# A change to a kernel

A Trainium2 kernel in Tile for eight cores. Each change is traced through the code before it is run; then its result is given, and at the end why.

## The inputs

From the reference program:

~~~python
kernel_name = 'mk_seq_postln_d1_jaxref_r8_615207'
_drawn_inputs = setup_float32
def setup_float32(seed: int=0):
    np.random.seed(seed)
    _w = jnp.asarray
    def _L0_attn_setup():
        import jax, jax.numpy as jnp
        import numpy as np
        from jax import lax
        D_MODEL = 128
        N_HEADS = 8
        D_HEAD = 64
        D_INNER = N_HEADS * D_HEAD
        B, T = (4, 512)
        LN_EPS = 1e-05
        NORM_EPS = 1e-12
        key = jax.random.key(0)
        ks = jax.random.split(key, 6)
        s_proj = (2.0 / (D_MODEL + D_INNER)) ** 0.5
        x = jax.random.normal(ks[0], (B, T, D_MODEL), jnp.float32)
        Wq = jax.random.normal(ks[1], (D_MODEL, D_INNER), jnp.float32) * s_proj
        Wk = jax.random.normal(ks[2], (D_MODEL, D_INNER), jnp.float32) * s_proj
        Wv = jax.random.normal(ks[3], (D_MODEL, D_INNER), jnp.float32) * s_proj
        Wa = jax.random.normal(ks[4], (D_MODEL, D_INNER), jnp.float32) * s_proj
        ba = jnp.full((D_INNER,), 3.0, jnp.float32)
        Wo = jax.random.normal(ks[5], (D_INNER, D_MODEL), jnp.float32) * s_proj
        gamma = jnp.ones((D_MODEL,), jnp.float32)
        beta = jnp.zeros((D_MODEL,), jnp.float32)
        return {'x': x, 'Wq': Wq, 'Wk': Wk, 'Wv': Wv, 'Wa': Wa, 'ba': ba, 'Wo': Wo, 'gamma': gamma, 'beta': beta}
    _L0_attn_in = _L0_attn_setup()
    def _L0_ffn_setup():
        import jax, jax.numpy as jnp
        import numpy as np
        H = 128
        F = 512
        E = 8
        K = 2
        B, S = (2, 128)
        key = jax.random.key(0)
        k0, k1, k2, k3, k4 = jax.random.split(key, 5)
        s = 0.02
        x = jax.random.normal(k0, (B, S, H), dtype=jnp.float32)
        Wr = jax.random.normal(k1, (E, H), dtype=jnp.float32) * s
        W1 = jax.random.normal(k2, (E, H, F), dtype=jnp.float32) * s
        W3 = jax.random.normal(k3, (E, H, F), dtype=jnp.float32) * s
        W2 = jax.random.normal(k4, (E, F, H), dtype=jnp.float32) * s
        return {'x': x, 'Wr': Wr, 'W1': W1, 'W2': W2, 'W3': W3}
    _L0_ffn_in = _L0_ffn_setup()
    _d = {'L0_attn_x': _L0_attn_in['x'], 'L0_attn_Wq': _L0_attn_in['Wq'], 'L0_attn_Wk': _L0_attn_in['Wk'], 'L0_attn_Wv': _L0_attn_in['Wv'], 'L0_attn_Wa': _L0_attn_in['Wa'], 'L0_attn_ba': _L0_attn_in['ba'], 'L0_attn_Wo': _L0_attn_in['Wo'], 'L0_attn_gamma': _L0_attn_in['gamma'], 'L0_attn_beta': _L0_attn_in['beta'], 'L0_ffn_Wr': _L0_ffn_in['Wr'], 'L0_ffn_W1': _L0_ffn_in['W1'], 'L0_ffn_W2': _L0_ffn_in['W2'], 'L0_ffn_W3': _L0_ffn_in['W3']}
    _x0 = _d['L0_attn_x']
    _d['L0_attn_x'] = jax.random.normal(jax.random.fold_in(jax.random.key(0), 1), (16, 256, 128), dtype=_x0.dtype)
    del _x0
    return _d
def setup_float32(seed=0):
    import zlib
    import numpy as np
    out = dict(_drawn_inputs(seed))
    spreads = {'L0_attn_ba': (3.0, 0.2), 'L0_attn_gamma': (1.0, 0.2), 'L0_attn_beta': (0.0, 0.1)}
    factors = {'L0_ffn_Wr': 7.781, 'L0_ffn_W1': 6.858, 'L0_ffn_W2': 6.834, 'L0_ffn_W3': 6.823}
    for name, (base, spread) in spreads.items():
        noise = np.random.default_rng([zlib.crc32(name.encode()), seed]).standard_normal(out[name].shape)
        drawn = base * np.exp(spread * noise) if base else spread * noise
        out[name] = jnp.asarray(drawn.astype(out[name].dtype))
    for name, factor in factors.items():
        out[name] = (out[name] * factor).astype(out[name].dtype)
    return out
def setup_inputs():
    return {k: jnp.asarray(v).astype(jnp.bfloat16) for k, v in setup_float32(0).items()}
~~~

## The kernel

This version passes the check below. Lines that stand in the diff are not repeated here, as marked.

~~~python
import numpy as np
import concourse.bass as bass
import concourse.tile as tile
from concourse import mybir
F32 = mybir.dt.float32
F32R = mybir.dt.float32r
F16 = mybir.dt.float16
BF = mybir.dt.bfloat16
ALU = mybir.AluOpType
ACTF = mybir.ActivationFunctionType
LN2 = 0.6931471805599453
def input_shard_spec():
    return {"L0_attn_x": (("core_a", "core_b", "hbm"), None, None)}
def _consts():
    p = np.arange(128)[:, None]
    f = np.arange(128)[None, :]
    ident = (p == f).astype(np.float32)
    cmask = (f >= p).astype(np.float32)
    m0 = -(p > f).astype(np.float32)
    m1 = (p <= f).astype(np.float32)
# ... lines 21 to 26 stand in the diff
    x = ins["L0_attn_x"]
    V, S, G, T, Y = nc.vector, nc.scalar, nc.gpsimd, nc.tensor, nc.sync
    c16n = _consts()
    import ml_dtypes
    c16d = nc.inline_tensor(c16n.astype(ml_dtypes.bfloat16))
# ... lines 32 to 65 stand in the diff
        ba = cp.tile([128, 512], BF, name="ba")
        V.memset(ba[:].bitcast(mybir.dt.uint32), 0)
        Y.dma_start(out=ba[0:1, :], in_=ins["L0_attn_ba"][:].rearrange("(o f) -> o f", o=1))
        wr = cp.tile([8, 128], BF, name="wr")
        Y.dma_start(out=wr[:], in_=ins["L0_ffn_Wr"][:, :])
        wts = {}
        for n in ("Wa", "Wk", "Wv", "Wq"):
            wts[n] = cp.tile([128, 512], F32R, name=n)
            G.dma_start(out=wts[n][:], in_=ins["L0_attn_" + n][:, :])
        wa, wk, wq, wv = (wts[n] for n in ("Wa", "Wk", "Wq", "Wv"))
        wo = cp.tile([128, 4, 128], F32R, name="wo")
        last = G.dma_start(out=wo[:], in_=ins["L0_attn_Wo"][:, :].rearrange("(i p) d -> p i d", p=128))
        w1 = cp.tile([128, 8, 512], BF, name="w1")
        w3 = cp.tile([128, 8, 512], BF, name="w3")
        w2 = cp.tile([128, 8, 4, 128], BF, name="w2")
        with tc.issue_after(last.ins):
            for h in range(2):
                e2 = slice(4 * h, 4 * h + 4)
                G.dma_start(out=w1[:, e2, :], in_=ins["L0_ffn_W1"][e2, :, :].rearrange("e p f -> p e f"))
                G.dma_start(out=w3[:, e2, :], in_=ins["L0_ffn_W3"][e2, :, :].rearrange("e p f -> p e f"))
                G.dma_start(out=w2[:, e2, :, :], in_=ins["L0_ffn_W2"][e2, :, :].rearrange("e (p c) d -> p e c d", c=4))
        identb, row0 = c16[:, 0:128], c16[:, 128:256]
        cmask = c16[:, 512:640]
        hind = c16[:, 640:642]
        idf = cp.tile([128, 128], F32, name="idf")
        V.tensor_copy(idf[:], identb)
        identf = idf[:]
        eps = cp.tile([128, 1], F32, name="eps")
        V.memset(eps[:], 1e-5)
        c8 = cp.tile([128, 1], F32, name="c8")
# ... lines 96 to 344 stand in the diff
~~~

## The check

Each version is built for the chip and then run in the instruction-level simulator with its race detector on. The run must end, and the outputs must be finite and agree with the reference within bounds. A version can fail by a data race, a semaphore race, a deadlock, NaN or inf, wrong values, a read of memory that it has not written, or a refusal by the build. The simulator fills memory that was never written with NaN and refuses most reads of bytes that still belong to an earlier tile. Tile gives a tile its slot at its first write; tiles of one tag take their slots in the order in which the code first writes them, while other ready work may be reordered; a deadlock over slots is found when the kernel is built.

## Change 1, to the kernel above

~~~diff
--- before.py
+++ after.py
@@ -21,6 +21,58 @@
     row0 = np.broadcast_to(p == 0, (128, 128)).astype(np.float32)
     hind = np.stack([(p[:, 0] < 64), (p[:, 0] >= 64)], axis=1).astype(np.float32)
     return np.concatenate([ident, row0, m0, m1, cmask, hind], axis=1)
+class _Op:
+    __slots__ = ("eng", "cost", "fn", "deps", "new", "use", "prio", "end", "succ", "pad")
+class _Plan:
+    LAT = {("PE", "PE"): 0.0, ("DVE", "DVE"): 0.13, ("ACT", "ACT"): 0.13, ("POOL", "POOL"): 0.1}
+    def __init__(self):
+        self.ops, self.users = [], {}
+    def add(self, eng, cost, fn, *deps, new=(), use=(), base=0.0, pad=None):
+        o = _Op()
+        o.eng, o.cost, o.fn, o.new, o.use, o.prio, o.pad = eng, cost, fn, list(new), list(use), base, pad
+        o.deps = [d for d in deps if d is not None]
+        o.end, o.succ = None, []
+        for d in o.deps:
+            d.succ.append(o)
+        for t in o.new + o.use:
+            self.users.setdefault(t, []).append(o)
+        self.ops.append(o)
+        return o
+    def order(self, nbanks, slack=0.12, start=0.0):
+        for o in reversed(self.ops):
+            o.prio = o.cost + max([o.prio] + [q.prio + 0.12 for q in o.succ])
+        free = {"PE": start, "ACT": start, "DVE": start, "POOL": start}
+        bank_at = [0.0] * nbanks
+        holder = [None] * nbanks
+        where, todo, out = {}, list(self.ops), []
+        while todo:
+            for k in range(nbanks):
+                t = holder[k]
+                if t is not None and all(u.end is not None for u in self.users[t]):
+                    bank_at[k], holder[k] = max(u.end for u in self.users[t]) + 0.12, None
+            avail = sorted((bank_at[k], k) for k in range(nbanks) if holder[k] is None)
+            cand = []
+            for o in todo:
+                if any(d.end is None for d in o.deps) or len(o.new) > len(avail):
+                    continue
+                est = max([free[o.eng]] + [d.end + self.LAT.get((d.eng, o.eng), 0.12) for d in o.deps])
+                if o.new:
+                    est = max(est, avail[len(o.new) - 1][0])
+                cand.append((est, o))
+            best = {}
+            for est, o in cand:
+                best[o.eng] = min(best.get(o.eng, 1e9), est)
+            eng = min(best, key=best.get)
+            est, o = max(((e, o) for e, o in cand if o.eng == eng and e <= best[eng] + slack), key=lambda c: (c[1].prio, -c[0]))
+            gap = est - free[eng]
+            for n, t in enumerate(o.new):
+                k = avail[n][1]
+                where[t], holder[k] = k, t
+            free[eng] = o.end = est + o.cost
+            todo.remove(o)
+            out.append((est, len(out), o, gap))
+        out.sort(key=lambda r: (r[0], r[1]))
+        return out, where
 def kernel(tc, ins, outs):
     nc = tc.nc
     out = outs[0]
@@ -32,34 +84,14 @@
     with (
         tc.sbuf_pool(name="const", bufs=1) as cp,
         tc.sbuf_pool(name="work", bufs=1) as wp,
-        tc.sbuf_pool(name="rot", bufs=3) as rp,
-        tc.psum_pool(name="psA", bufs=4) as pA,
-        tc.psum_pool(name="psB", bufs=3) as pB,
-        tc.psum_pool(name="psC", bufs=1) as pC,
+        tc.sbuf_pool(name="rot", bufs=6) as rp,
+        tc.psum_pool(name="ps", bufs=1) as pp,
     ):
-        act_seen = {6: [], 18: []}
-        act_load = {}
-        def act(tbl, *a, **k):
-            r = S.activation(*a, **k)
-            if tbl in act_load:
-                tc.add_manual_dep(r.ins, act_load[tbl].ins.name,
-                                  mybir.DependencyInfo(mybir.DependencyClass.NoSync, mybir.DependencyReason.DATA),
-                                  reason="table")
-            act_seen[tbl].append(r)
-            return r
-        def load_table(tbl, name, after):
-            r = S.preload_act_table_set(name)
-            for q in act_seen.get(after, []):
-                tc.add_manual_dep(r.ins, q.ins.name,
-                                  mybir.DependencyInfo(mybir.DependencyClass.NoSync, mybir.DependencyReason.DATA),
-                                  reason="table")
-            act_load[tbl] = r
         xt = wp.tile([128, 4, 128], BF, name="xt")
         for b in range(2):
-            Y.dma_start(out=xt[:, 2 * b:2 * b + 2, :], in_=x[b, :, :].rearrange("(c p) d -> p c d", p=128))
+            Y.dma_start(out=xt[:, 2 * b:2 * b + 2, :], in_=x[b, :, :].rearrange("(p c) d -> p c d", c=2))
         c16 = cp.tile([128, 642], BF, name="c16")
         S.dma_start(out=c16[:], in_=c16d[:, :])
-        load_table(6, "natural_log_exp_and_others", None)
         gb = cp.tile([128, 2], BF, name="gb")
         Y.dma_start(out=gb[:, 0:1], in_=ins["L0_attn_gamma"][:].rearrange("(p o) -> p o", o=1))
         Y.dma_start(out=gb[:, 1:2], in_=ins["L0_attn_beta"][:].rearrange("(p o) -> p o", o=1))
@@ -96,249 +128,307 @@
         V.memset(c8[:], 8.0 * LN2)
         zt = cp.tile([128, 512], BF, name="zt")
         V.memset(zt[:].bitcast(mybir.dt.uint32), 0)
-        warm = pB.tile([128, 512], F32, name="warm", tag="B")
-        for _ in range(14):
-            T.matmul(warm[:], zt[:, 0:128], zt[:], start=True, stop=True)
         mcum = cp.tile([128, 2, 128], F16, name="mcum")
         V.tensor_copy(mcum[:].rearrange("p a b -> p (a b)"), c16[:, 256:512])
         gbf = cp.tile([128, 2], F32, name="gbf")
         V.tensor_copy(gbf[:], gb[:])
         wrT = cp.tile([128, 8], BF, name="wrT")
-        def newton_rsqrt(y, var, n):
-            v = rp.tile([128, n], F32, name="nv")
-            t = rp.tile([128, n], F32, name="nt")
-            V.tensor_scalar(v[:], var, 1e-5, None, ALU.add)
-            V.tensor_scalar(y[:].bitcast(mybir.dt.int32), v[:].bitcast(mybir.dt.int32), -0.5, 1597463007.0, ALU.mult, ALU.add)
-            for _ in range(3):
-                V.scalar_tensor_tensor(t[:], y[:], -0.5, y[:], ALU.mult, ALU.mult)
-                V.tensor_tensor(t[:], t[:], v[:], ALU.mult)
-                V.scalar_tensor_tensor(y[:], t[:], 1.5, y[:], ALU.add, ALU.mult)
+        id16 = cp.tile([128, 128], F16, name="id16")
+        V.tensor_copy(id16[:], identb)
         vz = []
         for b in range(2):
             t = wp.tile([128, 2, 4, 4, 64], F32R, name=f"vz{b}")
             (V if b == 0 else G).memset(t[:, :, :, 1:3, :].bitcast(F32), 0.0)
             vz.append(t)
-        st_all = {}
-        def stats(name, src, n=2):
-            st = rp.tile([128, n, 6], F32, name="st")
-            mv = rp.tile([128, n, 2], F32, name="mv")
-            rs = rp.tile([128, n], F32, name="rs")
-            for j in range(n):
-                V.bn_stats(st[:, j, :], src[:, j, :])
-            for j in range(n):
-                V.bn_aggr(mv[:, j, :], st[:, j, :])
-            if name == "l0":
-                act(6, rs[:], mv[:, :, 1], ACTF.Ln, bias=eps[:])
-                act(6, rs[:], rs[:], ACTF.Exp, scale=-0.5)
-            else:
-                newton_rsqrt(rs, mv[:, :, 1], n)
-            return mv, rs
-        D = [dict() for _ in range(2)]
-        def front(b):
-            d = D[b]
+        every = wp.tile([128, 2, 8, 256], BF, name="every")
+        mine = [wp.tile([128, 256], BF, name=f"mine{b}") for b in range(2)]
+        plan = _Plan()
+        add = plan.add
+        ps, sb = {}, {}
+        PE, ACT, DVE, POOL = "PE", "ACT", "DVE", "POOL"
+        def tile(name, shape, dt=F32, pool=None):
+            sb[name] = (pool or wp).tile(shape, dt, name=name)
+            return sb[name]
+        def pv(name, n, pat=None, **k):
+            ap = ps[name][:, 0:n]
+            return ap.rearrange(pat, **k) if pat else ap
+        cm = cmask.rearrange("p (o f) -> p o f", o=1).broadcast_to([128, 2, 128])
+        expset = []
+        def newton(y, v, t, src, dep, eng, e, cost):
+            d = add(eng, cost, lambda: e.tensor_scalar(v[:], src, 1e-5, None, ALU.add), dep)
+            d = add(eng, cost, lambda: e.tensor_scalar(y[:].bitcast(mybir.dt.int32), v[:].bitcast(mybir.dt.int32), -0.5, 1597463007.0, ALU.mult, ALU.add), d)
+            for _ in range(3):
+                d = add(eng, cost, lambda: e.tensor_tensor(t[:], y[:], y[:], ALU.mult), d)
+                d = add(eng, cost, lambda: e.tensor_tensor(t[:], t[:], v[:], ALU.mult), d)
+                d = add(eng, cost, lambda: e.tensor_scalar(t[:], t[:], -0.5, 1.5, ALU.mult, ALU.add), d)
+                d = add(eng, cost, lambda: e.tensor_tensor(y[:], y[:], t[:], ALU.mult), d)
+            return d
+        def stats(tag, src, dep, how, use=()):
+            st, mv, rs = tile("st" + tag, [128, 2, 6]), tile("mv" + tag, [128, 2, 2]), tile("rs" + tag, [128, 2])
+            ag = []
+            for j in range(2):
+                d = add(DVE, 0.2, lambda j=j: V.bn_stats(st[:, j, :], src(j)), dep, use=use)
+                ag.append(add(DVE, 0.08, lambda j=j: V.bn_aggr(mv[:, j, :], st[:, j, :]), d))
+            if how == "pool":
+                nv, nt = tile("nv" + tag, [128, 2]), tile("nt" + tag, [128, 2])
+                a = add(POOL, 0.05, lambda: None, *ag)
+                return mv, rs, newton(rs, nv, nt, mv[:, :, 1], a, POOL, G, 0.2)
+            d = add(ACT, 0.19, lambda: S.activation(rs[:], mv[:, :, 1], ACTF.Ln, bias=eps[:]), *ag, how)
+            d = add(ACT, 0.1, lambda: S.activation(rs[:], rs[:], ACTF.Exp, scale=-0.5), d)
+            return mv, rs, d
+        R = [dict() for _ in range(2)]
+        tab6 = add(ACT, 1.28, lambda: S.preload_act_table_set("natural_log_exp_and_others"))
+        def attention(b):
+            r = R[b]
             x_b = xt[:, 2 * b:2 * b + 2, :]
-            mv, rs = stats("l0", x_b)
-            xh = wp.tile([128, 2, 128], F32, name=f"xh{b}")
-            for j in range(2):
-                V.tensor_scalar(xh[:, j, :], x_b[:, j, :], mv[:, j, 0:1], rs[:, j:j + 1], ALU.subtract, ALU.mult)
-            xhT = pB.tile([128, 2, 128], F32, name="xhT", tag="B")
-            for j in range(2):
-                T.transpose(xhT[:, j, :], xh[:, j, :], identf)
-            xnT = wp.tile([128, 256], F32R, name=f"xnT{b}")
-            V.tensor_scalar(xnT[:], xhT[:].rearrange("p a b -> p (a b)"), gbf[:, 0:1], gbf[:, 1:2], ALU.mult, ALU.add)
-            sp = wp.tile([128, 2, 512], F16, name=f"sp{b}")
-            for j in range(2):
-                zp = pB.tile([128, 512], F32, name="zp", tag="B")
-                T.matmul(zp[:], row0, ba[:], start=True, stop=False)
-                T.matmul(zp[:], xnT[:, 128 * j:128 * (j + 1)], wa[:], start=False, stop=True)
-                u = rp.tile([128, 512], F32, name="u")
-                act(6, u[:], zp[:], ACTF.Exp, scale=-1.0)
-                V.tensor_scalar(u[:], u[:], 1e18, None, ALU.min)
-                act(6, sp[:, j, :], u[:], ACTF.Ln, bias=1.0)
-            kps = []
-            ss = pC.tile([128, 2, 8], F32, name="ss", tag="C")
+            mv, rs, d = stats(f"a{b}", lambda j: x_b[:, j, :], None, tab6)
+            expset.append(d)
+            xh = tile(f"xh{b}", [128, 2, 128])
+            xhT, xnT = f"xhT{b}", tile(f"xnT{b}", [128, 256], F32R)
+            tr = []
+            for j in range(2):
+                q = add(DVE, 0.26, lambda j=j: V.tensor_scalar(xh[:, j, :], x_b[:, j, :], mv[:, j, 0:1], rs[:, j:j + 1], ALU.subtract, ALU.mult), d)
+                tr.append(add(PE, 0.15, lambda j=j: T.transpose(pv(xhT, 256)[:, 128 * j:128 * (j + 1)], xh[:, j, :], identf), q,
+                              new=[xhT] if j == 0 else [], use=[xhT] if j else []))
+            xn = add(DVE, 0.45, lambda: V.tensor_scalar(xnT[:].rearrange("p (q j) -> p j q", j=2), pv(xhT, 256, "p (j q) -> p j q", j=2),
+                                                        gbf[:, 0:1], gbf[:, 1:2], ALU.mult, ALU.add), *tr, use=[xhT])
+            sp = tile(f"sp{b}", [128, 2, 512], F16)
+            spd = []
+            for j in range(2):
+                zt_ = f"z{b}{j}"
+                u = tile(f"u{b}{j}", [128, 512])
+                def zmm(j=j, zt_=zt_):
+                    T.matmul(pv(zt_, 512), row0, ba[:], start=True, stop=False)
+                    T.matmul(pv(zt_, 512), xnT[:, 128 * j:128 * (j + 1)], wa[:], start=False, stop=True)
+                z = add(PE, 0.53, zmm, xn, new=[zt_])
+                uu = add(ACT, 0.48, lambda u=u, zt_=zt_: S.activation(u[:], pv(zt_, 512), ACTF.Exp, scale=-1.0), z, tab6, use=[zt_])
+                spd.append(add(ACT, 0.52, lambda u=u, j=j: S.activation(sp[:, j, :], u[:], ACTF.Ln, bias=1.0), uu))
+            expset.extend(spd)
+            kh, qh = tile(f"kh{b}", [128, 4, 256], F32R), tile(f"qh{b}", [128, 4, 256], F32R)
+            ssn = f"ss{b}"
+            hat, ssd = [], []
             for ip in range(2):
-                kp = pA.tile([128, 2, 256], F32, name="kp", tag="A")
-                for k in range(2):
-                    i = 2 * ip + k
-                    T.matmul(kp[:, k, :], wk[:, 128 * i:128 * (i + 1)], xnT[:], start=True, stop=True)
-                kps.append(kp)
-                ksq = rp.tile([128, 2, 256], BF, name="ksq")
-                act(6, ksq[:], kp[:], ACTF.Square)
-                for k in range(2):
-                    i = 2 * ip + k
-                    for j in range(2):
-                        T.matmul(ss[:, j, 2 * i:2 * i + 2], ksq[:, k, 128 * j:128 * (j + 1)], hind, start=True, stop=True)
-            rn = wp.tile([128, 2, 8], F32, name=f"rn{b}")
-            V.tensor_scalar(rn[:], ss[:], 1e-24, None, ALU.max)
-            act(6, rn[:], rn[:], ACTF.Ln, scale=65536.0)
-            act(6, rn[:], rn[:], ACTF.Exp, scale=-0.5, bias=c8[:])
-            for j in range(2):
-                vp = pB.tile([128, 4, 2, 64], F32, name="vp", tag="B")
-                T.matmul(vp[:].rearrange("p a b c -> p (a b c)"), xnT[:, 128 * j:128 * (j + 1)], wv[:], start=True, stop=True)
-                V.tensor_tensor(vz[b][:, j, :, ::3, :], vp[:],
-                                rn[:, j, :].rearrange("p (i two o) -> p i two o", two=2, o=1).broadcast_to([128, 4, 2, 64]),
-                                ALU.mult)
-            kh = wp.tile([128, 4, 256], F32R, name=f"kh{b}")
-            qh = wp.tile([128, 4, 256], F32R, name=f"qh{b}")
-            for ip in range(2):
-                Pp = pB.tile([128, 2, 256], F32, name="Pp", tag="B")
-                for k in range(2):
-                    i = 2 * ip + k
-                    for j in range(2):
-                        T.matmul(Pp[:, k, 128 * j:128 * (j + 1)], sp[:, j, 128 * i:128 * (i + 1)], mcum[:, j, :], start=True, stop=True)
-                qp = pB.tile([128, 2, 256], F32, name="qp", tag="B")
-                for k in range(2):
-                    i = 2 * ip + k
-                    T.matmul(qp[:, k, :], wq[:, 128 * i:128 * (i + 1)], xnT[:], start=True, stop=True)
-                em = rp.tile([128, 2, 256], F32, name="em")
-                act(6, em[:], Pp[:], ACTF.Exp)
-                ep = rp.tile([128, 2, 256], F32, name="ep")
-                act(6, ep[:], Pp[:], ACTF.Exp, scale=-1.0)
                 isl = slice(2 * ip, 2 * ip + 2)
-                V.tensor_tensor(kh[:, isl, :], kps[ip][:], em[:], ALU.mult)
-                V.tensor_tensor(qh[:, isl, :], qp[:], ep[:], ALU.mult)
-            d.update(kh=kh, qh=qh)
-        def score(b):
-            d = D[b]
-            kh, qh = d["kh"], d["qh"]
-            at0 = wp.tile([128, 2, 4, 256], F32R, name=f"at0{b}")
-            at1 = wp.tile([128, 2, 4, 128], F32R, name=f"at1{b}")
-            cm = cmask.rearrange("p (o f) -> p o f", o=1)
-            s1 = [pB.tile([128, 4, 128], F32, name="s1", tag="B") for _ in range(2)]
-            for ip in range(2):
-                s0 = [pA.tile([128, 2, 256], F32, name="s0", tag="A") for _ in range(2)]
-                for k in range(2):
-                    i = 2 * ip + k
+                Pn, kn, qn = f"P{b}{ip}", f"k{b}{ip}", f"q{b}{ip}"
+                em, ep = tile(f"em{b}{ip}", [128, 2, 256]), tile(f"ep{b}{ip}", [128, 2, 256])
+                ksq = tile(f"ksq{b}{ip}", [128, 2, 256], BF)
+                def pmm(ip=ip, Pn=Pn):
+                    for k in range(2):
+                        i = 2 * ip + k
+                        for j in range(2):
+                            T.matmul(pv(Pn, 512)[:, 256 * k + 128 * j:256 * k + 128 * (j + 1)], sp[:, j, 128 * i:128 * (i + 1)], mcum[:, j, :], start=True, stop=True)
+                def kqmm(w, n, ip=ip):
+                    for k in range(2):
+                        i = 2 * ip + k
+                        T.matmul(pv(n, 512)[:, 256 * k:256 * (k + 1)], w[:, 128 * i:128 * (i + 1)], xnT[:], start=True, stop=True)
+                P = add(PE, 0.3, pmm, *spd, new=[Pn], pad=Pn)
+                e1 = add(ACT, 0.48, lambda em=em, Pn=Pn: S.activation(em[:].rearrange("p a b -> p (a b)"), pv(Pn, 512), ACTF.Exp), P, use=[Pn])
+                e2 = add(ACT, 0.48, lambda ep=ep, Pn=Pn: S.activation(ep[:].rearrange("p a b -> p (a b)"), pv(Pn, 512), ACTF.Exp, scale=-1.0), P, use=[Pn])
+                expset.extend([e1, e2])
+                K = add(PE, 0.27, lambda kn=kn, ip=ip: kqmm(wk, kn, ip), P, new=[kn], pad=kn)
+                Q = add(PE, 0.27, lambda qn=qn, ip=ip: kqmm(wq, qn, ip), P, e1, new=[qn], pad=qn)
+                sq = add(ACT, 0.48, lambda ksq=ksq, kn=kn: S.activation(ksq[:].rearrange("p a b -> p (a b)"), pv(kn, 512), ACTF.Square), K, use=[kn])
+                hk = add(DVE, 0.6, lambda isl=isl, kn=kn, em=em: V.tensor_tensor(kh[:, isl, :], pv(kn, 512, "p (a b) -> p a b", a=2), em[:], ALU.mult), K, e1, use=[kn])
+                hq = add(DVE, 0.6, lambda isl=isl, qn=qn, ep=ep: V.tensor_tensor(qh[:, isl, :], pv(qn, 512, "p (a b) -> p a b", a=2), ep[:], ALU.mult), Q, e2, use=[qn])
+                hat.append((hk, hq))
+                def ssmm(ip=ip, ksq=ksq):
+                    for k in range(2):
+                        i = 2 * ip + k
+                        for j in range(2):
+                            T.matmul(pv(ssn, 16)[:, 8 * j + 2 * i:8 * j + 2 * i + 2], ksq[:, k, 128 * j:128 * (j + 1)], hind, start=True, stop=True)
+                ssd.append(add(PE, 0.1, ssmm, sq, new=[ssn] if ip == 0 else [], use=[ssn] if ip else []))
+            rn = tile(f"rn{b}", [128, 2, 8])
+            d = add(DVE, 0.08, lambda: V.tensor_scalar(rn[:].rearrange("p a b -> p (a b)"), pv(ssn, 16), 1e-24, None, ALU.max), *ssd, use=[ssn])
+            d = add(ACT, 0.11, lambda: S.activation(rn[:], rn[:], ACTF.Ln, scale=65536.0), d)
+            rnd = add(ACT, 0.2, lambda: S.activation(rn[:], rn[:], ACTF.Exp, scale=-0.5, bias=c8[:]), d)
+            expset.append(rnd)
+            vzd = []
+            for j in range(2):
+                vn = f"v{b}{j}"
+                m = add(PE, 0.27, lambda j=j, vn=vn: T.matmul(pv(vn, 512), xnT[:, 128 * j:128 * (j + 1)], wv[:], start=True, stop=True), xn, ssd[1], new=[vn], pad=vn)
+                vzd.append(add(DVE, 0.6, lambda j=j, vn=vn: V.tensor_tensor(
+                    vz[b][:, j, :, ::3, :], pv(vn, 512, "p (i two d) -> p i two d", i=4, two=2),
+                    rn[:, j, :].rearrange("p (i two o) -> p i two o", two=2, o=1).broadcast_to([128, 4, 2, 64]), ALU.mult), m, rnd, use=[vn]))
+            at = tile(f"at{b}", [128, 4, 2, 3, 128], F32R)
+            oT = tile(f"oT{b}", [128, 4, 256], F32R)
+            ypn = f"yp{b}"
+            last = []
+            for i in range(4):
+                hk, hq = hat[i // 2]
+                sn = [f"s{b}{i}{par}" for par in range(2)]
+                def smm(i=i, sn=sn):
                     for par in range(2):
                         rows = slice(64 * par, 64 * par + 64)
-                        T.matmul(s0[par][:, k, :], kh[rows, i, 0:128], qh[rows, i, :], start=True, stop=True)
+                        T.matmul(pv(sn[par], 256), kh[rows, i, 0:128], qh[rows, i, :], start=True, stop=True)
                     for par in range(2):
                         rows = slice(64 * par, 64 * par + 64)
-                        T.matmul(s1[par][:, i, :], kh[rows, i, 128:256], qh[rows, i, 128:256], start=True, stop=True)
-                isl = slice(2 * ip, 2 * ip + 2)
+                        T.matmul(ps[sn[par]][:, 256:384], kh[rows, i, 128:256], qh[rows, i, 128:256], start=True, stop=True)
+                s = add(PE, 0.4, smm, hk, hq, new=sn, pad=sn[0])
+                ad = []
                 for par in range(2):
-                    V.tensor_tensor(at0[:, par, isl, 0:128], s0[par][:, :, 0:128], cm.broadcast_to([128, 2, 128]), ALU.mult)
-                    act(6, at0[:, par, isl, 128:256], s0[par][:, :, 128:256], ACTF.Copy)
-            for par in range(2):
-                V.tensor_tensor(at1[:, par, :, :], s1[par][:], cm.broadcast_to([128, 4, 128]), ALU.mult)
-            oT = wp.tile([128, 4, 256], F32R, name=f"oT{b}")
-            yp = pC.tile([128, 2, 128], F32, name="yp", tag="C")
-            for ip in range(2):
-                op = pA.tile([128, 2, 256], F32, name="op", tag="A")
-                first = True
-                for k in range(2):
-                    i = 2 * ip + k
+                    ad.append(add(ACT, 0.16, lambda i=i, par=par, sn=sn: S.activation(at[:, i, par, 1, :], ps[sn[par]][:, 128:256], ACTF.Copy), s, use=[sn[par]]))
+                    ad.append(add(DVE, 0.34, lambda i=i, par=par, sn=sn: V.tensor_tensor(
+                        at[:, i, par, 0::2, :], pv(sn[par], 384, "p (a b) -> p a b", a=3)[:, 0::2, :], cm, ALU.mult), s, use=[sn[par]]))
+                on = f"o{b}{i}"
+                def avmm(i=i, on=on):
                     for par in range(2):
-                        T.matmul(op[:, k, :], vz[b][:, 0, i, 2 * par:2 * par + 2, :].rearrange("p a b -> p (a b)"), at0[:, par, i, :],
-                                 start=first, stop=False, skip_group_check=True)
-                        first = False
+                        T.matmul(pv(on, 256), vz[b][:, 0, i, 2 * par:2 * par + 2, :].rearrange("p a b -> p (a b)"),
+                                 at[:, i, par, 0:2, :].rearrange("p a b -> p (a b)"), start=(par == 0), stop=False, skip_group_check=True)
                     for par in range(2):
-                        T.matmul(op[:, k, 128:256], vz[b][:, 1, i, 2 * par:2 * par + 2, :].rearrange("p a b -> p (a b)"), at1[:, par, i, :],
-                                 start=False, stop=True, skip_group_check=True)
-                act(6, oT[:, 2 * ip:2 * ip + 2, :], op[:], ACTF.Copy)
-                for k in range(2):
-                    i = 2 * ip + k
+                        T.matmul(ps[on][:, 128:256], vz[b][:, 1, i, 2 * par:2 * par + 2, :].rearrange("p a b -> p (a b)"),
+                                 at[:, i, par, 2, :], start=False, stop=True, skip_group_check=True)
+                a = add(PE, 0.53, avmm, *ad, *vzd, new=[on], pad=on)
+                o = add(ACT, 0.27, lambda i=i, on=on: S.activation(oT[:, i, :], pv(on, 256), ACTF.Copy), a, use=[on])
+                def proj(i=i):
                     for j in range(2):
-                        T.matmul(yp[:, j, :], oT[:, i, 128 * j:128 * (j + 1)], wo[:, i, :],
+                        T.matmul(pv(ypn, 256)[:, 128 * j:128 * (j + 1)], oT[:, i, j::2], wo[:, i, :],
                                  start=(i == 0 and j == 0), stop=(i == 3), skip_group_check=True)
-            y = wp.tile([128, 2, 128], F32, name=f"y{b}")
-            V.scalar_tensor_tensor(y[:], xt[:, 2 * b:2 * b + 2, :], 2.0, yp[:], ALU.mult, ALU.add)
-            mv, rs = stats("l1", y)
-            x1 = wp.tile([128, 2, 128], F32, name=f"x1{b}")
-            for j in range(2):
-                V.tensor_scalar(x1[:, j, :], y[:, j, :], mv[:, j, 0:1], rs[:, j:j + 1], ALU.subtract, ALU.mult)
-            xp = pB.tile([128, 256], F32, name="x1Tp", tag="B")
-            for j in range(2):
-                T.transpose(xp[:, 128 * j:128 * (j + 1)], x1[:, j, :], identf)
-            xhi = wp.tile([128, 256], BF, name=f"xhi{b}")
-            act(6, xhi[:], xp[:], ACTF.Copy)
-            xlo = wp.tile([128, 256], BF, name=f"xlo{b}")
-            V.tensor_tensor(xlo[:], xp[:], xhi[:], ALU.subtract)
-            d.update(xhi=xhi, xlo=xlo)
-        def router(b):
-            d = D[b]
-            xhi, xlo = d["xhi"], d["xlo"]
-            lgx = pC.tile([128, 512], F32, name="lgx", tag="C")
-            lgp = lgx[:, 0:16].rearrange("p (j e) -> p j e", j=2)
-            rsd = lgx[:, 256:512].rearrange("p (j h) -> p j h", j=2)
-            first = True
-            for j in range(2):
-                for part in (xhi, xlo):
-                    T.matmul(lgp[:, j, :], part[:, j::2], wrT[:], start=first, stop=part is xlo, skip_group_check=True)
-                    first = False
-                for part in (xhi, xlo):
-                    T.matmul(rsd[:, j, :], part[:, j::2], identb, start=False, stop=part is xlo, skip_group_check=True)
-            lg = wp.tile([128, 2, 8], F32, name=f"lg{b}")
-            V.tensor_copy(lg[:], lgp)
-            acc = wp.tile([128, 2, 128], F32, name=f"acc{b}")
-            V.tensor_copy(acc[:], rsd)
-            m8 = wp.tile([128, 2, 8], F32, name=f"m8{b}")
-            for j in range(2):
-                V.max(m8[:, j, :], lg[:, j, :])
-            th = wp.tile([128, 2, 1], F32, name=f"th{b}")
-            V.tensor_tensor(th[:], m8[:, :, 0:1], m8[:, :, 1:2], ALU.subtract)
-            act(18, th[:], th[:], ACTF.Tanh, scale=0.5)
-            g1 = wp.tile([128, 2, 8], F32, name=f"g1{b}")
-            V.tensor_tensor(g1[:], lg[:], m8[:, :, 0:1].broadcast_to([128, 2, 8]), ALU.is_ge)
-            g2 = wp.tile([128, 2, 8], F32, name=f"g2{b}")
-            V.tensor_tensor(g2[:], lg[:], m8[:, :, 1:2].broadcast_to([128, 2, 8]), ALU.is_ge)
-            w2nd = wp.tile([128, 2, 1], F32, name=f"w2nd{b}")
-            V.tensor_scalar(w2nd[:], th[:], -0.5, 0.5, ALU.mult, ALU.add)
-            V.tensor_tensor(g1[:], g1[:], th[:].broadcast_to([128, 2, 8]), ALU.mult)
-            V.tensor_tensor(g2[:], g2[:], w2nd[:].broadcast_to([128, 2, 8]), ALU.mult)
-            ww = wp.tile([128, 2, 8], F32, name=f"ww{b}")
-            V.tensor_tensor(ww[:], g1[:], g2[:], ALU.add)
-            d.update(ww=ww, acc=acc)
-        def moe(b, e):
-            d = D[b]
-            xhi, ww, acc = d["xhi"], d["ww"], d["acc"]
-            yp = pB.tile([128, 2, 128], F32, name="ye", tag="B")
-            first = True
-            for cpair in range(2):
-                h1 = pA.tile([128, 2, 256], F32, name="h1", tag="A")
-                h3 = pA.tile([128, 2, 256], F32, name="h3", tag="A")
-                for hh, w in ((h1, w1), (h3, w3)):
-                    for k in range(2):
-                        T.matmul(hh[:, k, :], w[:, e, 2 * cpair + k::4], xhi[:], start=True, stop=True)
-                g = rp.tile([128, 2, 256], BF, name="g")
-                act(18, g[:], h1[:], ACTF.Silu)
-                hm = rp.tile([128, 2, 256], BF, name="hm")
-                V.tensor_tensor(hm[:], h3[:], g[:], ALU.mult)
-                for k in range(2):
-                    c = 2 * cpair + k
+                last = [add(PE, 0.27, proj, o, *last, new=[ypn] if i == 0 else [], use=[ypn] if i else [])]
+            y = tile(f"y{b}", [128, 2, 128])
+            r["y"] = y
+            r["yd"] = add(DVE, 0.34, lambda: V.scalar_tensor_tensor(y[:], x_b, 2.0, pv(ypn, 256, "p (a b) -> p a b", a=2), ALU.mult, ALU.add), *last, use=[ypn])
+        def norm1(b):
+            r = R[b]
+            y = r["y"]
+            mv, rs, d = stats(f"b{b}", lambda j: y[:, j, :], r["yd"], tab6 if b == 0 else "pool")
+            if b == 0:
+                expset.append(d)
+            r.update(mv=mv, rs=rs, rsd=d)
+        def router(b, tab):
+            r = R[b]
+            y, mv, rs, d = r["y"], r["mv"], r["rs"], r["rsd"]
+            x1 = tile(f"x1{b}", [128, 2, 128])
+            xpn = f"xp{b}"
+            x1d, tr = [], []
+            for j in range(2):
+                x1d.append(add(DVE, 0.26, lambda j=j: V.tensor_scalar(x1[:, j, :], y[:, j, :], mv[:, j, 0:1], rs[:, j:j + 1], ALU.subtract, ALU.mult), d))
+                tr.append(add(PE, 0.2, lambda j=j: T.transpose(pv(xpn, 256)[:, 128 * j:128 * (j + 1)], x1[:, j, :], identf), x1d[j],
+                              new=[xpn] if j == 0 else [], use=[xpn] if j else []))
+            xhi, xlo = tile(f"xhi{b}", [128, 256], BF), tile(f"xlo{b}", [128, 256], BF)
+            x16 = tile(f"x16{b}", [128, 2, 128], F16)
+            hi = add(ACT, 0.27, lambda: S.activation(xhi[:], pv(xpn, 256), ACTF.Copy), *tr, use=[xpn])
+            lo = add(DVE, 0.34, lambda: V.tensor_tensor(xlo[:], pv(xpn, 256), xhi[:], ALU.subtract), hi, use=[xpn])
+            h16 = add(ACT, 0.31, lambda: S.activation(x16[:], x1[:], ACTF.Copy), *x1d)
+            lgn, yan = f"lg{b}", f"ya{b}"
+            prev, yad = [], None
+            for part, pd in ((xhi, hi), (xlo, lo)):
+                def lmm(part=part):
                     for j in range(2):
-                        T.matmul(yp[:, j, :], hm[:, k, j::2], w2[:, e, c, :], start=first, stop=(c == 3), skip_group_check=True)
-                        first = False
-            for j in range(2):
-                V.scalar_tensor_tensor(acc[:, j, :], yp[:, j, :], ww[:, j, e:e + 1], acc[:, j, :], ALU.mult, ALU.add)
-        every = wp.tile([128, 2, 8, 256], BF, name="every")
-        def finish_ln(b):
-            d = D[b]
-            mv, rs = stats("l2", d["acc"])
-            mine = wp.tile([128, 256], BF, name=f"mine{b}")
-            for j in range(2):
-                V.tensor_scalar(mine[:, 128 * j:128 * (j + 1)], d["acc"][:, j, :], mv[:, j, 0:1], rs[:, j:j + 1], ALU.subtract, ALU.mult)
-            d.update(mine=mine)
-        for b in range(2):
-            front(b)
-            if b == 0:
-                wrT_ps = pB.tile([128, 8], BF, name="wrT_ps", tag="B")
-                T.transpose(wrT_ps[:], wr[:], c16[0:8, 0:8])
-                V.tensor_copy(wrT[:], wrT_ps[:])
-        for b in range(2):
-            score(b)
-        load_table(18, "silu_and_others", 6)
-        for b in range(2):
-            router(b)
-        for b in range(2):
-            for e in range(8):
-                moe(b, e)
-            finish_ln(b)
+                        T.matmul(pv(lgn, 16)[:, 8 * j:8 * j + 8], part[:, 128 * j:128 * (j + 1)], wrT[:],
+                                 start=(part is xhi and j == 0), stop=part is xlo, skip_group_check=True)
+                def rmm(part=part):
+                    for j in range(2):
+                        T.matmul(pv(yan, 256)[:, 128 * j:128 * (j + 1)], part[:, 128 * j:128 * (j + 1)], identb,
+                                 start=(part is xhi and j == 0), stop=False, skip_group_check=True)
+                prev = [add(PE, 0.06, lmm, pd, *prev, new=[lgn] if part is xhi else [], use=[lgn] if part is xlo else [])]
+                yad = add(PE, 0.15, rmm, pd, yad, new=[yan] if part is xhi else [], use=[yan] if part is xlo else [])
+            lg = lambda: pv(lgn, 16, "p (j e) -> p j e", j=2)
+            m8, th = tile(f"m8{b}", [128, 2, 8]), tile(f"th{b}", [128, 2, 1])
+            g1, g2, ww = tile(f"g1{b}", [128, 2, 8]), tile(f"g2{b}", [128, 2, 8]), tile(f"ww{b}", [128, 2, 8])
+            md = [add(DVE, 0.08, lambda j=j: V.max(m8[:, j, :], lg()[:, j, :]), *prev, use=[lgn]) for j in range(2)]
+            d = add(DVE, 0.07, lambda: V.tensor_tensor(th[:], m8[:, :, 0:1], m8[:, :, 1:2], ALU.subtract), *md)
+            thd = add(ACT, 0.1, lambda: S.activation(th[:], th[:], ACTF.Tanh, scale=0.5), d, tab)
+            d2 = add(DVE, 0.09, lambda: V.tensor_tensor(g2[:], lg(), m8[:, :, 1:2].broadcast_to([128, 2, 8]), ALU.is_ge), *md, use=[lgn])
+            d1 = add(DVE, 0.09, lambda: V.tensor_tensor(g1[:], lg(), m8[:, :, 0:1].broadcast_to([128, 2, 8]), ALU.is_ge), *md, use=[lgn])
+            d2 = add(DVE, 0.08, lambda: V.tensor_scalar(g2[:], g2[:], 0.5, None, ALU.mult), d2)
+            d1 = add(DVE, 0.09, lambda: V.tensor_tensor(g1[:], g1[:], g2[:], ALU.subtract), d1, d2)
+            wd = [add(DVE, 0.14, lambda j=j: V.scalar_tensor_tensor(ww[:, j, :], g1[:, j, :], th[:, j, :], g2[:, j, :], ALU.mult, ALU.add), thd, d1) for j in range(2)]
+            dg = tile(f"dg{b}", [128, 8, 2, 128], F16)
+            xw = tile(f"xw{b}", [128, 8, 256], BF)
+            xwd = []
+            for q in range(4):
+                esl = slice(2 * q, 2 * q + 2)
+                dd = []
+                if b == 0 and q == 0:
+                    for k in range(2):
+                        for j in range(2):
+                            dd.append(add(DVE, 0.16, lambda k=k, j=j: V.tensor_scalar(dg[:, k, j, :], id16[:], ww[:, j, k:k + 1], None, ALU.mult), *wd))
+                else:
+                    for k in range(2):
+                        dd.append(add(POOL, 0.6, lambda e=2 * q + k: G.tensor_tensor(
+                            dg[:, e, :, :], id16[:].rearrange("p (o q) -> p o q", o=1).broadcast_to([128, 2, 128]),
+                            ww[:, :, e:e + 1].broadcast_to([128, 2, 128]), ALU.mult), *wd))
+                wn = f"w{b}{q}"
+                def wmm(q=q, wn=wn):
+                    for k in range(2):
+                        for j in range(2):
+                            T.matmul(pv(wn, 512)[:, 256 * k + 128 * j:256 * k + 128 * (j + 1)], x16[:, j, :], dg[:, 2 * q + k, j, :], start=True, stop=True)
+                w = add(PE, 0.3, wmm, *dd, h16, new=[wn], pad=wn)
+                xwd.append(add(ACT, 0.48, lambda esl=esl, wn=wn: S.activation(xw[:, esl, :], pv(wn, 512, "p (a b) -> p a b", a=2), ACTF.Copy), w, use=[wn]))
+            r.update(xhi=xhi, xw=xw, hi=hi, xwd=xwd, yad=yad, yan=yan)
+        silus, muls = [], []
+        def moe(b, tab):
+            r = R[b]
+            xhi, xw, yan = r["xhi"], r["xw"], r["yan"]
+            prev, pg, ph3 = r["yad"], None, None
+            for un in range(16):
+                e, c2 = un // 2, un % 2
+                n1, n3 = f"h1{b}{un}", f"h3{b}{un}"
+                box = {}
+                def hmm_(w, n, x, e=e, c2=c2):
+                    for k in range(2):
+                        T.matmul(pv(n, 512)[:, 256 * k:256 * (k + 1)], w[:, e, 2 * c2 + k::4], x, start=True, stop=True)
+                def silu(n1=n1, box=box):
+                    box["g"] = rp.tile([128, 512], BF, name="g")
+                    S.activation(box["g"][:], pv(n1, 512), ACTF.Silu)
+                def mul(n3=n3, box=box):
+                    box["hm"] = rp.tile([128, 512], BF, name="hm")
+                    V.tensor_tensor(box["hm"][:], pv(n3, 512), box["g"][:], ALU.mult)
+                def w2mm(e=e, c2=c2, box=box):
+                    for k in range(2):
+                        c = 2 * c2 + k
+                        for j in range(2):
+                            T.matmul(pv(yan, 256)[:, 128 * j:128 * (j + 1)], box["hm"][:, 256 * k + 128 * j:256 * k + 128 * (j + 1)], w2[:, e, c, :],
+                                     start=False, stop=(e == 7 and c == 3), skip_group_check=True)
+                a1 = add(PE, 0.27, lambda n1=n1, f=hmm_: f(w1, n1, xhi[:]), r["hi"], muls[-4] if len(muls) > 3 else None, new=[n1], pad=n1)
+                g = add(ACT, 0.48, silu, a1, tab, pg, use=[n1])
+                silus.append(g)
+                a3 = add(PE, 0.27, lambda n3=n3, f=hmm_, e=e: f(w3, n3, xw[:, e, :]), r["xwd"][e // 2], a1, new=[n3], pad=n3)
+                m = add(DVE, 0.6, mul, g, a3, ph3, use=[n3])
+                muls.append(m)
+                prev = add(PE, 0.27, w2mm, m, prev, use=[yan])
+                pg, ph3 = g, m
+            r["yd2"] = prev
+        def norm2(b, how):
+            r = R[b]
+            yan = r["yan"]
+            mv, rs, d = stats(f"c{b}", lambda j: pv(yan, 256)[:, 128 * j:128 * (j + 1)], r["yd2"], how, use=[yan])
+            for j in range(2):
+                add(DVE, 0.26, lambda j=j: V.tensor_scalar(mine[b][:, 128 * j:128 * (j + 1)], pv(yan, 256)[:, 128 * j:128 * (j + 1)],
+                                                          mv[:, j, 0:1], rs[:, j:j + 1], ALU.subtract, ALU.mult), d, use=[yan], base=20.0 if b == 0 else 0.0)
+        def wrt():
+            T.transpose(ps["wrt"][:].bitcast(BF)[:, 0:8], wr[:], c16[0:8, 0:8])
+        wd0 = add(PE, 0.1, wrt, new=["wrt"])
+        add(DVE, 0.07, lambda: V.tensor_copy(wrT[:], ps["wrt"][:].bitcast(BF)[:, 0:8]), wd0, use=["wrt"], base=30.0)
+        attention(0)
+        attention(1)
+        norm1(0)
+        tab18 = add(ACT, 1.28, lambda: S.preload_act_table_set("silu_and_others"), *expset)
+        norm1(1)
+        router(0, tab18)
+        router(1, tab18)
+        moe(0, tab18)
+        moe(1, tab18)
+        norm2(0, "pool")
+        tab6b = add(ACT, 1.28, lambda: S.preload_act_table_set("natural_log_exp_and_others"), *silus)
+        norm2(1, tab6b)
+        order, where = plan.order(8)
+        eng = {mybir.EngineType.PE, mybir.EngineType.Activation, mybir.EngineType.DVE}
+        with tc.manual_schedule(engines=eng):
+            warm = pp.tile([128, 512], F32, name="warm", tag="bank7")
+            for _ in range(11):
+                T.matmul(warm[:], zt[:, 0:128], zt[:], start=True, stop=True)
+            for est, _, o, gap in order:
+                for t in o.new:
+                    ps[t] = pp.tile([128, 512], F32, name=t, tag=f"bank{where[t]}")
+                if o.pad is not None and est > 6.0:
+                    for _ in range(min(3, int(gap / 0.27))):
+                        T.matmul(ps[o.pad][:], zt[:, 0:128], zt[:], start=True, stop=True, skip_group_check=True)
+                o.fn()
         for b in range(2):
             ev = every[:, b, :, :]
             with tc.collective(replica_groups=[list(range(8))], shared_outs=[ev], sems=1) as cc:
                 (recv,) = cc.sems
-                cc.remote_dma_broadcast_einops(ev, D[b]["mine"][:], remote_sem=recv, repeat="R p f -> S p R f")
+                cc.remote_dma_broadcast_einops(ev, mine[b][:], remote_sem=recv, repeat="R p f -> S p R f")
                 cc.wait_inc(recv, 16, acquire=[ev])
             Y.dma_start(out=out[:, :, :].rearrange("(r b) (p j) d -> b p r (j d)", b=2, j=2)[b], in_=ev)
~~~

### Trace

1. Hunks in order.
 - Hunk 1 adds `_Op` and `_Plan`, a list scheduler over PE, ACT, DVE, POOL and eight banks.
 - Hunk 2 replaces psA/psB/psC by `ps` with bufs=1, sets `rot` to 6 bufs, drops the activation-table helpers, and loads x as `"(p c) d -> p c d"`.
 - Hunk 3 moves the warm-up to tag `bank7`, adds `id16`, and rebuilds every phase as planned closures. The router weight is folded into `xw`, the residual and all experts accumulate in `ya{b}`, and LN square roots run on ACT or Pool. Emission happens inside `tc.manual_schedule` for PE, ACT and DVE. The collective now reads `mine[b]`.

2. Token layout. Partition p, chunk j now holds token 2p+j. `xhT` has columns 128j+q; the write through `xnT[:].rearrange("p (q j) -> p j q", j=2)` puts (j,q) at column 2q+j, so `xnT` is in token order, which the cumulative sums and mask need. `oT[:, i, j::2]` returns to rows 2p+j, matching `x_b` in y. Later `part[:, 128 * j:128 * (j + 1)]` stays j-major, and the output view `(p j) d` with j=2 gives 2p+j. The layout is consistent.

3. Scores. `sn[par]` receives columns 0:256 (key block 0) and 256:384 (key block 1, query block 1). The DVE read `[:, 0::2, :]` takes 0:128 and 256:384, both diagonal blocks; ACT copies 128:256. All 384 columns are written. The second matmul's start clears bits, not data, as the Trainium skill's PSUM page states. Row tiles 0–63 and 64–127 use separate banks, so the row-tile collision that page warns about does not arise inside a group. The pad into `sn[0]` uses all rows, then row tile 0 overlaps it.

4. Accumulation groups. `on`: par 0 starts over 256 columns, par 1 adds, and the two 128:256 matmuls add. `ypn`: start at i=0, j=0 only; j=1 finds clear bits and overwrites. `yan`: start at xhi, j=0; xlo adds through the `yad` chain; all 16 units add with start=False. No pad names `yan`, `lgn`, `ypn` or `ssn`, so no zero matmul clears an open group. Every other tensor occupies its own bank.

5. Router arithmetic. g2 becomes 0.5 for the top two; g1 minus g2 gives +0.5 for the first, −0.5 for the second, 0 elsewhere; `ww = g1*th + g2` yields (1±tanh(d/2))/2. `x16` as stationary times diagonal `dg` gives [d, token'] scaled per token, at column 128j+q, the same columns as `xhi`. Scaling the linear h3 branch equals scaling the expert output. F16 and bf16 rounding is of the size already present in the bf16 activations.

6. The removed `min 1e18` clamp: does u overflow? z has spread near 0.63 about a bias near 3, so exp(−z) stays small. Closed.

7. Activation tables. Exp and Ln of both batches and of `norm1(0)` enter `expset`, directly or as predecessors; `tab18` waits for all. Tanh and Silu depend on `tab`. `tab6b` depends on `silus`; does it follow the tanh of batch 1? Silu at un=4 needs `muls[-4]`, which needs a3, hence `xwd`, `wd`, `thd`. Yes. ACT is in the manual set, so that order is kept.

8. Closures. Loop lambdas bind j, ip, kn, em, Pn, i, sn, on by default arguments; `newton` closes over its arguments. `tile` is redefined inside `kernel`, and no printed line there uses the module.

9. Emission order against data. A dependent's est is at least its producer's end, costs are positive, so the sort by est keeps producers first. A bank's next tenant starts at least 0.12 after the last user, so all old users are emitted first. But `ssd[1]` lists `use=[ssn]` with no dependency on `ssd[0]`: can it be emitted before `ps[ssn]` exists? P0 comes first, K0 precedes K1, the two squares have equal priority and ties fall to the first added. The first comes first. The transposes of `xhT` and `xp` behave likewise: j=0 is produced first on DVE.

10. Can the planner run out of banks? Before `tab18`, batch 0 can hold four `h1` (un 0–3 have no mul dependency) plus `ya0` and briefly `lg0`. Two banks remain: `ss1` and one cycling bank for P, k, q, z; each drains without another bank, so `expset` completes and silu frees `h1`. Scores need two banks, but `tab18` does not need batch 1's scores. Afterwards `h3` exists only once `xwd` is done, and drains through silu and mul. No cycle found.

11. `rot` slots. g: silu(un) follows mul(un−4), so six slots suffice. hm: no dependency ties mul(un+6) to w2mm(un). If mul(6) were emitted before w2mm(0), DVE could wait for PE while PE waits for banks. By hand: m chains at 0.6+0.13=0.73 per unit; a1 and a3 take 0.54, and w2mm needs 0.27. In the first period the gap is 0.19, above slack 0.12, so w2mm(0) runs; the next gap is 0.11, so a1 wins. About one w2mm runs per two units.

12. Does that lag exceed six? Priorities above the common tail: w2mm(j) carries (16−j)·0.39, a1(k+4) about (12−k)·0.72+1.2. At k=6, j=3: 5.1 against 5.5, a1 still wins. At k=8, j=4: 4.7 against 4.1, w2mm wins. The lag thus tops out near four or five and then shrinks. At the batch boundary `base=20.0` lifts batch 0's w2mm above all of batch 1. Six slots appear enough, though the estimate neglects other DVE work.

13. Space. Large work tiles: vz 16 KiB, at 24, kh/qh 16, em/ep 16, u 8, oT 8, every 8, dg 8, xw 8, sp 4, ksq 4, about 120 KiB. Constants near 40, rot 12, small ones near 10. About 182 KiB against roughly 208. PSUM is exactly eight one-bank tags.

14. Operands. Pool touches only SBUF (`mv`, `nv`, `nt`, `rs`, `dg`, `id16`, `ww`, among others). Each DVE instruction has at most one PSUM tensor: `y` reads `x_b` and `ypn`, `xlo` reads `xp` and `xhi`. `wrt` writes eight bf16 elements, an even unit-step run, at a word start. ACT and DVE readers of one bank (kn, sn) are serialised by dependency tracking. The integer seed of `newton` moves to Pool unchanged; the Trainium skill does not say how Pool rounds it, but three Newton steps absorb a small seed error.

15. Weighing. The riskiest new access is the `hm` rotation under a fixed engine order, held by the priority crossover and `bufs=6`; next is `ssn` first written by the ip=0 closure. Neither leads to a failure in the traced trips. The forecast is a pass, with deadlock as the main residual.

Verdict before the run: it passes the check (chance of passing: 73 in 100).

### Result

The version passed the check.

## Why change 1 passed

A near version deadlocked:

~~~text
concourse.bass_interp.DeadlockException: Deadlock detected!
Tile g_576 (needed by I-577, InstActivation from kernel.py::373) is waiting for a slot of tag 'g' (without tag= or offset=, a tile's tag is its name) of pool 'rot' (bufs=4); all of that tag's slots are held by g_515, g_528, g_544, g_561.
Tile w00_592 (needed by I-593, InstMatmult from kernel.py::355) is waiting for a slot of tag 'bank3' of pool 'ps' (bufs=1); all of that tag's slots are held by h104_539.
If the tiles on a line above must be live at the same time, raise bufs= for their tag or give some of them another tag.
[cut]
~~~

From that version to this one:

~~~diff
--- before.py
+++ after.py
@@ -85,5 +85,5 @@
         tc.sbuf_pool(name="const", bufs=1) as cp,
         tc.sbuf_pool(name="work", bufs=1) as wp,
-        tc.sbuf_pool(name="rot", bufs=4) as rp,
+        tc.sbuf_pool(name="rot", bufs=6) as rp,
         tc.psum_pool(name="ps", bufs=1) as pp,
     ):
@@ -357,5 +357,5 @@
                 xwd.append(add(ACT, 0.48, lambda esl=esl, wn=wn: S.activation(xw[:, esl, :], pv(wn, 512, "p (a b) -> p a b", a=2), ACTF.Copy), w, use=[wn]))
             r.update(xhi=xhi, xw=xw, hi=hi, xwd=xwd, yad=yad, yan=yan)
-        silus = []
+        silus, muls = [], []
         def moe(b, tab):
             r = R[b]
@@ -381,9 +381,10 @@
                             T.matmul(pv(yan, 256)[:, 128 * j:128 * (j + 1)], box["hm"][:, 256 * k + 128 * j:256 * k + 128 * (j + 1)], w2[:, e, c, :],
                                      start=False, stop=(e == 7 and c == 3), skip_group_check=True)
-                a1 = add(PE, 0.27, lambda n1=n1, f=hmm_: f(w1, n1, xhi[:]), r["hi"], silus[-3] if len(silus) > 2 else None, new=[n1], pad=n1)
+                a1 = add(PE, 0.27, lambda n1=n1, f=hmm_: f(w1, n1, xhi[:]), r["hi"], muls[-4] if len(muls) > 3 else None, new=[n1], pad=n1)
                 g = add(ACT, 0.48, silu, a1, tab, pg, use=[n1])
                 silus.append(g)
                 a3 = add(PE, 0.27, lambda n3=n3, f=hmm_, e=e: f(w3, n3, xw[:, e, :]), r["xwd"][e // 2], a1, new=[n3], pad=n3)
                 m = add(DVE, 0.6, mul, g, a3, ph3, use=[n3])
+                muls.append(m)
                 prev = add(PE, 0.27, w2mm, m, prev, use=[yan])
                 pg, ph3 = g, m
~~~

The place most likely to break is a cycle between rot slots and PSUM banks. `order` models eight banks but no slots of `g` or `hm`, so for those slots only dependencies and the estimated timing keep its order feasible.

In the near version `a1` waited, beyond `r["hi"]`, only for `silus[-3]`. Silus could then run ahead of the muls that free `g`. The message shows it: four `g` slots are held, `g_576` waits for a fifth, and `w00_592` waits for bank3, held by `h104_539` (batch 0, un 4). From the code, the blocked activation is that unit's silu: while `w00` is unwritten no mul can have run, so the four held `g` tiles are those of un 0 to 3. It needs mul(0) to free a slot; mul(0) needs `h3` of un 0, which needs `r["xwd"][e // 2]`, which needs `w00`, which needs bank3. The planner had counted bank3 as freed by the silu.

Now `muls[-4] if len(muls) > 3 else None` gates `a1`. `h104` cannot be placed until mul(0) is planned, and mul(0) comes after `w00`. Silu(un) follows mul(un−4), so in the plan at most four `g` tiles are live and `bufs=6` covers them. Either edit alone: not run.

The deciding rule comes from code and message: a tile's slot is freed only after its last use, and a fixed engine order must respect that.

On a chip. No chip run of this version is shown, and a pass in the simulator leaves that open.

The trace in hindsight. The forecast was right. Step 11 decided it: "silu(un) follows mul(un−4), so six slots suffice". It did not draw the cycle through `w00` and its bank, but its reason closes that cycle.

Step 9, "ties fall to the first added": the key is `(c[1].prio, -c[0])`, so equal priority goes first to the lower est.

Step 13, "small ones near 10": xh, xnT, y and x1 (2 KiB each), plus xhi, xlo, x16, mine and xt (1 KiB each), already make 13 KiB; the total still fits.

Step 9 leaves out that `ssd[0]` needs a free bank and `ssd[1]` does not. Steps 11 and 12 rest on estimated timing for `hm`. The pass settles both doubts, and the space, for this plan only; Pool's rounding only as far as the simulator.

To carry over. When a hand-written planner fixes engine order but models only PSUM banks, check that every rotating SBUF tile it ignores is bounded by a dependency on the op that frees it, and follow that op's producers back to the banks they need.
